# Two cross-attention layers with a mixture-of-experts block and a feed-forward network

A Trainium2 kernel in Tile, and a series of changes to it. Each change is traced through the code, then its result is given.

The kernel runs cross-attention layer 0, a routed expert block, cross-attention layer 1 and a feed-forward network over 2048 tokens in 16 tiles of 128. Most matmul operands are kept as pairs of fp16 halves, a high part and a low part, so that `mm3` recovers most of fp32 with three products. Each attention layer is a `Plan`: steps are entered with a slot and a rank, and `run` traces them slot by slot in rank order, which fixes each pinned engine's program order. During layer 0, `weight_steps` loads 24 expert weight blocks through ScalarE's DMA queue into `raw`, splits each with `high` on ScalarE and `low` on VectorE into `halves`, and stores the halves to the DRAM tile `wd`. Tile supplies the semaphores and gives each tile a slot of its tag at its first write.

## The inputs

The reference program's inputs, by name, type and shape:

~~~text
x: float32 [2, 1024, 256]
ctx_768: float32 [2, 154, 192]
g_xattn: float32 [2]
g_ffn: float32 [2]
L0_xattn_Wq: float32 [256, 1024]
L0_xattn_Wk: float32 [192, 1024]
L0_xattn_Wv: float32 [192, 1024]
L0_xattn_Wo: float32 [1024, 256]
L0_xattn_bo: float32 [256]
L0_ffn_W1: float32 [8, 256, 1024]
L0_ffn_b1: float32 [8, 1024]
L0_ffn_W2: float32 [8, 512, 256]
L0_ffn_b2: float32 [8, 256]
L0_ffn_Wr: float32 [256, 8]
L0_ffn_br: float32 [8]
L1_xattn_Wq: float32 [256, 1024]
L1_xattn_Wk: float32 [192, 1024]
L1_xattn_Wv: float32 [192, 1024]
L1_xattn_Wout: float32 [1024, 256]
L1_xattn_bout: float32 [256]
L1_ffn_cn_w1: float32 [256, 256]
L1_ffn_cn_b1: float32 [256]
L1_ffn_cn_w2: float32 [256, 128]
L1_ffn_cn_b2: float32 [128]
L1_ffn_cn_w3: float32 [128, 64]
L1_ffn_cn_b3: float32 [64]
L1_ffn_cn_w4: float32 [64, 1]
L1_ffn_cn_b4: float32 [1]
L1_ffn_gc_w1: float32 [256, 128]
L1_ffn_gc_b1: float32 [128]
L1_ffn_gc_w2: float32 [128, 64]
L1_ffn_gc_b2: float32 [64]
L1_ffn_gc_w3: float32 [64, 1]
L1_ffn_gc_b3: float32 [1]
L1_ffn_adaptive_range: float32 [1]
~~~

## The kernel

This version passes the check below. Parts that the changes do not touch are left out, as marked.

~~~python
import math
from contextlib import ExitStack
import numpy as np
import concourse.bacc as _bacc
import concourse.bass as bass
import concourse.tile as _tile
from concourse import mybir
from concourse._compat import with_exitstack
from concourse.bass_utils import run_bass_kernel_spmd
F32 = mybir.dt.float32
F16 = mybir.dt.float16
I32 = mybir.dt.int32
U32 = mybir.dt.uint32
AF = mybir.ActivationFunctionType
ALU = mybir.AluOpType
AX = mybir.AxisListType
PSUM = bass.MemoryType.PSUM
DRAM = bass.MemoryType.DRAM
P = 128
D = 256
NTOK = 2048
NT = NTOK // P
NB = 2
KEYS = 308
UNITS = 8
UPAD = 320
NCH = UNITS * UPAD // P
EPS = 1e-5
NE = 8
HID = 512
MT = 2 * NTOK // P + NE - 1
FGAP = 3
QTR = UNITS // 2
SX = 16.0
SW = 64.0
SP = 4096.0
SU = 64.0
class Ordered:
    def __init__(self, tc, engine):
        self.tc, self.engine = tc, engine
    def __getattr__(self, name):
        f = getattr(self.engine, name)
        def call(*a, **k):
            ins = f(*a, **k)
            self.tc.keep_in_program_order(ins)
            return ins
        return call
# ... lines 48 to 55 left out
class Plan:
    def __init__(self):
        self.slots, self.now, self.count = {}, -6, 0
    def at(self, slot, rank, f, *a):
        assert slot >= self.now
        self.slots.setdefault(slot, []).append((rank, self.count, f, a))
        self.count += 1
    def run(self):
        while self.slots:
            todo = self.slots.get(self.now, [])
            while todo:
                todo.sort(key=lambda e: e[:2])
                rank, _, f, a = todo.pop(0)
                f(*a)
            self.slots.pop(self.now, None)
            self.now += 1
class Kern:
    def __init__(self, ctx, tc, ins, out):
        self.ctx, self.tc, self.ins, self.out = ctx, tc, ins, out
        self.nc = self.pinned = Engines(tc)
    def free_order(self, on):
        self.nc = self.tc.nc if on else self.pinned
    def split_steps(self, hi, lo, src, scale, act=True):
        nc = self.nc
        def high():
            if act:
                nc.scalar.activation(hi, src, AF.Copy, scale=scale)
            else:
                nc.vector.tensor_scalar_mul(hi, src, scale)
        def low():
            nc.vector.scalar_tensor_tensor(lo, src, scale, hi, ALU.mult, ALU.subtract)
        return high, low
    def split(self, *a, **k):
        for f in self.split_steps(*a, **k):
            f()
    def mm3(self, ps, a, b, first=True, last=True):
        mm = self.nc.tensor.matmul
        mm(ps, a[0], b[0], start=first, stop=False)
        mm(ps, a[0], b[1], start=False, stop=False)
        mm(ps, a[1], b[0], start=False, stop=last)
    def consts(self):
        nc, tc, ins = self.nc, self.tc, self.ins
        cp = self.cp
        g = cp.tile([P, 4], F32, name="gates")
        nc.sync.dma_start(g[:, 0:2], ins["g_xattn"].broadcast_to([P, 2]))
        nc.sync.dma_start(g[:, 2:4], ins["g_ffn"].broadcast_to([P, 2]))
        self.tg = cp.tile([P, 4], F32, name="tgates")
        nc.scalar.activation(self.tg, g, AF.Tanh)
        self.tgu = cp.tile([P, 2], F32, name="tgu")
        nc.vector.tensor_scalar_mul(self.tgu, self.tg[:, 0:2], SU / (SX * SW))
    def layernorm(self, pool, xt, hl, tag="ln", bufs=3):
        nc = self.nc
        st = pool.tile([P, 6], F32, name=f"{tag}_st", bufs=bufs)
        mv = pool.tile([P, 2], F32, name=f"{tag}_mv", bufs=bufs)
        rs = pool.tile([P, 1], F32, name=f"{tag}_rs", bufs=bufs)
        xn = pool.tile([P, D], F32, name=f"{tag}_xn", bufs=bufs)
        def moments():
            nc.vector.bn_stats(st, xt)
            nc.vector.bn_aggr(mv, st)
            nc.gpsimd.tensor_scalar(rs, mv[:, 1:2], EPS, 1.0 / (SX * SX), ALU.add, ALU.mult)
            nc.gpsimd.tensor_tensor(rs, rs, self.nhalf, ALU.pow)
        def scale():
            nc.vector.tensor_scalar(xn, xt, mv[:, 0:1], rs, ALU.subtract, ALU.mult)
        def high():
            nc.scalar.copy(hl[:, 0:D], xn)
        def low():
            nc.gpsimd.tensor_tensor(hl[:, D : 2 * D], xn, hl[:, 0:D], ALU.subtract)
        return moments, scale, high, low
    def load_ctx(self, wpool):
        nc, pool = self.nc, self.cp
        cT = self.ins["ctxT"]
        a = wpool.tile([P, KEYS], F32, name="ctx_a")
        b = wpool.tile([P, KEYS], F32, name="ctx_b")
# ... lines 129 to 131 left out
        self.c1 = [pool.tile([P, KEYS], F16, name=f"c1_{i}") for i in range(2)]
        self.c2 = [pool.tile([P, KEYS], F16, name=f"c2_{i}") for i in range(2)]
        def convert():
            self.split(self.c1[0], self.c1[1], a, SX)
            self.split(self.c2[0], self.c2[1], b, SX)
        return convert
    def ctx_weight(self, pool, w, pair, tag, bufs):
        nc = self.nc
        s = slice(pair * D, (pair + 1) * D)
        a = pool.tile([P, D], F32, name="cw_a", bufs=2)
        b = pool.tile([P, D], F32, name="cw_b", bufs=2)
        nc.sync.dma_start(a, w[0:P, s])
        nc.sync.dma_start(b[0:64], w[P:192, s])
        nc.sync.dma_start(b[64:128], w[P:192, s])
        hi, lo, st = (pool.tile([P, D], F16, name=f"{tag}_{n}", bufs=bufs) for n in ("hi", "lo", "st"))
        def convert():
            nc.scalar.activation(hi, a, AF.Copy, scale=SW)
            nc.scalar.activation(st, b, AF.Copy, scale=SW)
            nc.vector.scalar_tensor_tensor(lo, a, SW, hi, ALU.mult, ALU.subtract)
            nc.vector.scalar_tensor_tensor(st[64:128], b[64:128], SW, st[64:128], ALU.mult, ALU.subtract)
        return (hi, lo, st), convert
    def ctx_project(self, o, w, i, k):
        mm = self.nc.tensor.matmul
        hi, lo, st = w
        s = slice(i * P, (i + 1) * P)
        mm(o, hi[:, s], self.c1[0][:, k], start=True, stop=False)
        mm(o, hi[:, s], self.c1[1][:, k], start=False, stop=False)
        mm(o, lo[:, s], self.c1[0][:, k], start=False, stop=False)
        mm(o, st[:, s], self.c2[0][:, k], start=False, stop=False)
        mm(o, st[0:64, s], self.c2[1][0:64, k], start=False, stop=True)
    def pair_jobs(self, dst, w, alloc, batch=None):
        sc = SX / (SX * SW)
        n = KEYS // 2
        ps = {}
        def at_unit(i):
            if isinstance(dst[1], int):
                return [t[:, 2 * dst[1] + i, :KEYS] for t in dst[0]]
            return [t[:, i, :KEYS] for t in dst]
        def project(i):
            ps[i] = alloc()
            self.ctx_project(ps[i][:, :KEYS], w(), i, slice(0, KEYS))
        def place(i):
            self.split(*at_unit(i), ps[i][:, :KEYS], sc)
        def project_b():
            ps[0] = alloc().rearrange("p (i k) -> p i k", i=2)
            for i in range(2):
                self.ctx_project(ps[0][:, i, :n], w(), i, slice(batch * n, (batch + 1) * n))
        def place_b():
            for h in range(2):
                r, k = slice(h * 64, h * 64 + 64), slice(h * n, h * n + n)
                self.split(*(t[r, :, k] for t in dst), ps[0][r, :, :n], sc)
        if batch is not None:
            return [(project_b, place_b)]
        return [(lambda: project(0), lambda: place(0)), (lambda: project(1), lambda: place(1))]
    def wo_pair(self, layer, pair, wpool, name, bufs):
        nc = self.nc
        wo = wpool.tile([P, 2, D], F32, name="wqo", bufs=2)
        nc.sync.dma_start(
            wo, self.ins[f"L{layer}_Wo"][pair * D : (pair + 1) * D].rearrange("(u p) d -> p u d", p=P)
        )
        wos = [wpool.tile([P, 2, D], F16, name=f"{name}_{i}", bufs=bufs) for i in range(2)]
        return wos, lambda: self.split(wos[0], wos[1], wo, SW)
    def u_jobs(self, layer, U, VT, wos, pair, alloc):
        nc = self.nc
        tg = self.tgu[:, layer : layer + 1]
        c0 = pair * 5
        jobs = []
        for cc, n in ((0, 2), (2, 1), (3, 2)):
            ps = {}
            def product(cc=cc, n=n, ps=ps):
                ps[0] = alloc()
                for i in range(n):
                    o = ps[0][:, i * D : (i + 1) * D]
                    r0 = (cc + i) * P
                    for j in range(2):
                        lo, hi = max(r0, j * UPAD), min(r0 + P, (j + 1) * UPAD)
                        if lo >= hi:
                            continue
                        k = slice(lo - j * UPAD, hi - j * UPAD)
                        self.mm3(o[lo - r0 : hi - r0], [v[:, j, k] for v in VT], [w[:, j, :] for w in wos()])
            def keep(cc=cc, n=n, ps=ps):
                dst = [t[:, c0 + cc : c0 + cc + n, :].rearrange("p c d -> p (c d)") for t in U]
                src = ps[0][:, : n * D]
                nc.scalar.activation(dst[0], src, AF.Copy, scale=tg)
                nc.vector.scalar_tensor_tensor(dst[1], src, tg, dst[0], ALU.mult, ALU.subtract)
            jobs.append((product, keep))
        return jobs
    def wq_pair(self, layer, ws, pair, wpool):
        nc = self.nc
        s = slice(pair * D, (pair + 1) * D)
        w = wpool.tile([P, 2, D], F32, name="wqo", bufs=2)
        nc.sync.dma_start(w, self.ins[f"L{layer}_Wq"][:, s].rearrange("(k p) d -> p k d", p=P))
        return lambda: self.split(ws[0][:, :, s], ws[1][:, :, s], w, SW)
    def open_arena(self, pool):
        self.W1 = [pool.tile([P, NE, 2, 2 * HID], F16, name=f"arena{k}") for k in range(2)]
        a, b = (t.rearrange("p e i h -> p (e i h)") for t in self.W1)
        n = [0, 0]
        def view(f, i, shape):
            size = math.prod(shape)
            v = f[:, n[i] : n[i] + size]
            n[i] += size
            names = "abcd"[: len(shape)]
            return v.rearrange(f"p ({' '.join(names)}) -> p {' '.join(names)}", **dict(zip(names, shape)))
        self.q = [[view(a, 0, (UNITS, 2 * P)) for _ in range(2)] for _ in range(2)]
# ... lines 236 to 239 left out
    def attention(self, layer, KT, U, wq, bo, get_x, put_x, pools, plan, load_x):
        nc = self.nc
        nb = len(KT)
        G = 2 if layer == 0 else 1
# ... lines 244 to 249 left out
        if not layer:
            self.nhalf = self.cp.tile([P, 1], F32, name="nhalf")
# ... lines 252 to 254 left out
        def prepare(t):
            blk, i = divmod(t, nblk)
            xT = self.xT[blk % 2]
            xt = xs[t] = get_x(t)
            hl = xp.tile([P, 2 * D], F16, name="xhl")
            steps = self.layernorm(xp, xt, hl)
            def turn():
                steps[3]()
                nc.sync.dma_start(xT[:, :, i * P : (i + 1) * P], hl, transpose=True)
                nc.gpsimd.tensor_tensor(xt, xt, bo, ALU.add)
            return (*steps[:3], turn)
        def project(blk, u0, n):
            xT, q = self.xT[blk % 2], self.q[blk % 2]
            ps = psp.tile([P, 512], F32, name="ps_q")
            for j in range(n):
                u = u0 + j
                for k in range(2):
                    self.mm3(
                        ps[:, j * D : (j + 1) * D],
                        [w[:, k, u * P : (u + 1) * P] for w in wq],
                        [xT[:, k, :], xT[:, 2 + k, :]],
                        first=k == 0,
                        last=k == 1,
                    )
            dst = [a[:, u0 : u0 + n, :].rearrange("p u t -> p (u t)") for a in q]
            return self.split_steps(dst[0], dst[1], ps[:, : n * D], SX / (SX * SW))
        def scores(t, g):
# ... lines 282 to 284 left out
            if g == 0:
                sms[t] = [pool.tile([P, UNITS * G], F32, name=n, bufs=3) for n in ("nm", "sm", "rc")]
            pss_t[t, g] = ps = pss.tile([P, 2, 512], F32, name="ps_s")
# ... lines 288 to 301 left out
        def exponent(t, g):
            nm, sm, rc = sms[t]
            ps = pss_t.pop((t, g))
            if g % 2 == 0:
                Es[t, g // 2] = pool.tile([P, UNITS // 2, KEYS], F32, name="E", bufs=3)
            E = Es[t, g // 2]
# ... lines 308 to 318 left out
        def normalize(t, h):
# ... lines 320 to 324 left out
            nc.gpsimd.tensor_tensor(Ev, Ev, rc[:, hs].unsqueeze(2).broadcast_to([P, 4 * G, keys]), ALU.mult)
        def high(t, h):
            f = nc.vector.tensor_copy if h and layer == 0 else nc.scalar.copy
            f(self.Pb[(2 * t + h) % 3][:, 0, :, :KEYS], Es[t, h])
        def low(t, h):
            Pt = self.Pb[(2 * t + h) % 3]
            e = nc.gpsimd if h and layer == 0 else nc.vector
            e.tensor_tensor(Pt[:, 1, :, :KEYS], Es.pop((t, h)), Pt[:, 0, :, :KEYS], ALU.subtract)
        def turn_p(t, h):
            i = (2 * t + h) % 3
            nc.sync.dma_start(
# ... lines 336 to 339 left out
        def weighted(t, g):
            b = t // (NT // NB) if nb == 2 else 0
            if g == 0:
                pos[t] = pso.tile([P, 512], F32, name="ps_o")
            po = pos[t]
            PT = self.PT[(2 * t + g // 2) % 3]
# ... lines 346 to 353 left out
            if g == 3:
                self.side = po[:, D:]
        def begin(t, slot):
            steps = prepare(t)
            steps[0]()
            at(slot + 3, 4, steps[1])
            at(slot + 4, 4, steps[2])
            at(slot + 6, 6, steps[3])
        def finish(t, slot):
            for d, rank, f in put_x(t, pos.pop(t)[:, :D], xs.pop(t)) or ():
                at(slot + d, rank, f)
        def start_q(blk, u, slot):
            hi, lo = project(blk, u, 1)
            at(slot + 1, 0.5, hi)
            at(slot + 1, 2.5, lo)
        def first_q(up):
            steps[up] = project(0, 2 * up, 2)
        def first_q_out(up):
            for f in steps.pop(up):
                f()
        steps = {}
        for t in range(NT):
            s = 4 * t
            for g in range(4):
# ... lines 378 to 380 left out
                at(s + 9 + g, 2, weighted, t, g)
            for h in range(2):
                e = s + 2 * h + 2
                at(e, 6, normalize, t, h)
                at(e + 2 - (h and not layer), 4.2, high, t, h)
                at(e + 3 - (h and not layer), 5 if h and not layer else 4, low, t, h)
                at(e + 3 - (h and not layer), 7, turn_p, t, h)
            at(s + 14, 3.5, finish, t, s + 14)
            if t % nblk == 0 and t + nblk < NT:
                for u in range(UNITS):
                    n = s + u + 1 if t else u // 2 + 4
                    at(n, 3, start_q, t // nblk + 1, u, n)
            if t >= 6:
                b = 4 * (t - 5) - 1 + layer
                at(b, 7, begin, t, b)
            if t >= 7:
                at(4 * (t - 6) - 1, 6, load_x, t)
        at(-1, 7, begin, 4, -1)
        at(1, 7, begin, 5, 1)
        for up in range(UNITS // 2):
            at(up - 1, 3.2, first_q, up)
            at(up - 1, 3.4, first_q_out, up)
        def prepare_pair(t):
            steps = [prepare(i) for i in (t, t + 1)]
            for f in zip(*steps):
                for g in f:
                    g()
        at(-5, 0, prepare_pair, 0)
        at(-1, 6, prepare_pair, 2)
    def gated_bias(self, name, gate, pool):
        nc = self.nc
        b = pool.tile([P, D], F32, name=f"gb_{name}")
        nc.sync.dma_start(b, self.ins[name].broadcast_to([P, D]))
        nc.vector.tensor_scalar_mul(b, b, self.tg[:, gate : gate + 1])
        return b
    def layer0_attention(self, x_in, x_out, xsd, wd, KT1, U1, right):
        nc, tc = self.nc, self.tc
        plan = Plan()
        with ExitStack() as es:
            pool = lambda n, b=1, s=es, **k: s.enter_context(tc.tile_pool(name=n, bufs=b, **k))
# ... lines 421 to 427 left out
            wk = pool("a0_work")
            stage = [ExitStack()]
            wp = pool("a0_w", s=stage[0])
            new_q = lambda: psp.tile([P, 512], F32, name="ps_q")
            new_o = lambda: pso.tile([P, 512], F32, name="ps_o")
            xin = {}
            def load_x(t):
                xin[t] = xp.tile([P, D], F32, name="xin", bufs=10)
                nc.sync.dma_start(xin[t], x_in[t * P : (t + 1) * P, :])
            def put_x(t, ps, xb):
                xo = xp.tile([P, D], F32, name="xo")
                nc.vector.scalar_tensor_tensor(xo, ps, 1.0 / (SP * SU), xb, ALU.mult, ALU.add)
                nc.sync.dma_start(x_out[t * P : (t + 1) * P, :], xo)
                return self.route_tile(t, xp, pso, xo, xsd)
            KT = [[p.tile([P, UNITS, KEYS], F16, name=f"KT{b}_{i}") for i in range(2)] for b, p in enumerate((k0, k1))]
            U = [[p.tile([P, NCH, D], F16, name=f"U{b}_{i}") for i in range(2)] for b, p in enumerate((k0, k1))]
            VT = [[wp.tile([P, 2, UPAD], F16, name=f"VT{b}_{i}") for i in range(2)] for b in range(2)]
            load_x(0)
            load_x(1)
            ctx_convert = self.load_ctx(wp)
            for t in (*KT[0], *VT[0], *VT[1]):
                nc.vector.memset(t, 0.0)
            at = plan.at
            W = {}
            def load_k(p):
                W["k", p] = self.ctx_weight(wp, self.ins["L0_Wk"], p, f"k{p}", 1)
                W["q", p] = self.wq_pair(0, self.wq0, p, wp)
            def convert_k(p):
                W["k", p][1]()
                W.pop(("q", p))()
            def load_v(p):
                W["v", p] = self.ctx_weight(wp, self.ins["L0_Wv"], p, f"v{p}", 1)
                W["o", p] = self.wo_pair(0, p, wp, f"wo{p}", 1)
            def convert_v(p):
                W["v", p][1]()
                W["o", p][1]()
            def k_job(p, b, alloc):
                return self.pair_jobs([t[:, 2 * p : 2 * p + 2] for t in KT[b]], lambda: W["k", p][0], alloc, b)[0]
            def v_job(p, b, alloc):
                return self.pair_jobs(VT[p % 2], lambda: W["v", p][0], alloc, b)[0]
            def u_jobs(p, b, alloc):
                return self.u_jobs(0, U[b], VT[p % 2], lambda: W["o", p][0], p, alloc)
            def vu_jobs(b, alloc):
                u = [u_jobs(p, b, alloc) for p in range(QTR)]
                v = [v_job(p, b, alloc) for p in range(QTR)]
                return [v[0], v[1], *u[0], v[2], *u[1], v[3], *u[2], *u[3]]
            self.consts()
            load_k(0)
            bo = self.gated_bias("L0_bo", 0, k1)
            load_x(2)
            load_x(3)
            load_k(1)
            at(-4, 0, ctx_convert)
            at(-3, 0, convert_k, 0)
            for p in range(QTR):
                product, keep = k_job(p, 0, new_q)
                at(p - 2 if p else -3, 3.3, product)
                if p < 3:
                    at(p - 1, 2.6, convert_k, p + 1)
                at(p - 1, 3.0, keep)
                if p > 1:
                    at(p - 4, 9, load_k, p)
                at(p - 1, 9.2, load_v, p)
                at(p, 4.5, convert_v, p)
            at(0, 9.5, self.moe_consts)
            n, last = 0, None
            for i, (product, keep) in enumerate(vu_jobs(0, new_o)):
                s = 2 + i * 7 // 16
                at(s, 3.5 + 0.02 * i, product)
                if last:
                    at(s, 3.51 + 0.02 * i, last)
                last = keep
            at(9, 2.6, last)
            late = vu_jobs(1, new_q) + [k_job(p, 1, new_q) for p in range(QTR)]
            for i, (product, keep) in enumerate(late):
                at(9 + i, 3.5, product)
                at(10 + i, 2.6, keep)
            early = 10 + len(late)
            def clear():
                for t in KT[1]:
                    nc.gpsimd.memset(t, 0.0)
            at(9, 9, clear)
            for t in range(4, 7):
                at(-2, 9, load_x, t)
            def next_stage():
                stage[0].close()
                stage[0] = ExitStack()
                stage[1:] = [pool("a0_stage", s=stage[0])]
            at(early, 9, next_stage)
            def weight_steps(src, dst, high, low):
                T = {}
                def load():
                    T["w"] = stage[1].tile(list(src.shape), F32, name="raw", bufs=2)
                    nc.scalar.dma_start(T["w"], src)
                    T["h"] = stage[1].tile([P, 2, *src.shape[1:]], F16, name="halves", bufs=3)
                def store():
                    nc.scalar.dma_start(dst, T["h"])
                at(max(high - 2, early), 9.5, load)
                at(high, 4, lambda: self.split_steps(T["h"][:, 0], T["h"][:, 1], T["w"], SW)[0]())
                at(low, 4, lambda: self.split_steps(T["h"][:, 0], T["h"][:, 1], T["w"], SW)[1]())
                at(low + 1, 3, store)
            slot = -(-early // 4) * 4
            for i in range(3 * NE):
                k, e = divmod(i, NE)
                if i < 2 * NE:
                    src = self.ins["L0_W1"][e, k * P : (k + 1) * P, :]
                else:
                    src = self.ins["L0_W2"][e].rearrange("(k p) d -> p k d", p=P)
                dst = wd[k, :, e]
                if k == 2:
                    dst = dst.rearrange("p i (k d) -> p i k d", d=D)
                weight_steps(src, dst, slot + 1 + i % 2, slot + 3 + i % 2)
                slot += 4 * (i % 2)
            def swap():
                kb.close()
                p = pool("k1", s=right, side="right")
                KT1[:] = [p.tile([P, UNITS, KEYS], F16, name=f"KT1_{i}") for i in range(2)]
                U1[:] = [p.tile([P, NCH, D], F16, name=f"U1_{i}") for i in range(2)]
            at(4 * (NT // NB - 1) + 8 + 3, 9, swap)
            VT1 = []
            def load_1(p):
                if p == 0:
                    stage.append(pool("a0_stage1", s=stage[0]))
                    VT1[:] = [stage[2].tile([P, 2, UPAD], F16, name=f"VT1_{i}") for i in range(2)]
                    for t in VT1:
                        nc.gpsimd.memset(t[:, :, KEYS:], 0.0)
                wp = stage[2]
                W["k", p] = self.ctx_weight(wp, self.ins["L1_Wk"], p, "k", 1)
                W["v", p] = self.ctx_weight(wp, self.ins["L1_Wv"], p, "v", 1)
                W["o", p] = self.wo_pair(1, p, wp, "wo", 1)
            def convert_1(p):
                W["k", p][1]()
                W["v", p][1]()
                W["o", p][1]()
            pending = [lambda: None]
            for p in range(QTR):
                s = 59 + 4 * p
                at(s, 9, load_1, p)
                at(s + 2, 4.5, convert_1, p)
                jobs = self.pair_jobs([KT1, p], lambda p=p: W["k", p][0], new_q)
                jobs += self.pair_jobs([VT1, 0], lambda p=p: W["v", p][0], new_q)
                jobs += self.u_jobs(1, U1, VT1, lambda p=p: W["o", p][0], p, new_q)
                for i, (product, keep) in enumerate(jobs):
                    n = s + 3 + i // 2
                    at(n, 3.6 + 0.02 * i, product)
                    at(n, 3.61 + 0.02 * i, pending[-1])
                    pending.append(keep)
            at(n + 1, 3.6, pending[-1])
            at(58, 3.6, self.route_half, 0, xp, new_q)
            self.attention(0, KT, U, self.wq0, bo, xin.pop, put_x, (wk, xp, psp, pss, pso), plan, load_x)
            for e in range(NE):
                at(65 + e, 9, lambda e=e: nc.sync.dma_start(self.W1[0][:, e], wd[0, :, e]))
            plan.run()
            stage[0].close()
    def layer1_attention(self, x1d, ysd, KT, U, wq, x3, o, sums):
        nc, tc = self.nc, self.tc
        plan = Plan()
        with ExitStack() as es:
            pool = lambda n, b=1, s=es, **k: s.enter_context(tc.tile_pool(name=n, bufs=b, **k))
            psp = pool("a1_psq", 2, space=PSUM)
            pss = pool("a1_pss", 2, space=PSUM)
            pso = pool("a1_pso", 2, space=PSUM)
            kp = pool("a1_k")
            xp = pool("a1_x", 2)
            wk = pool("a1_work")
            bo = self.gated_bias("L1_bo", 1, kp)
            xin = {}
            def load_x(t):
                x1 = xp.tile([P, D], F32, name="x1", bufs=7)
                nc.sync.dma_start(x1, x1d[t * P : (t + 1) * P, :])
                xin[t] = [x1]
                for k in range(2):
                    y = xp.tile([P, D], F32, name=f"yg{k}", bufs=7)
                    c = k * NT + t
                    nc.gpsimd.indirect_dma_start(
                        y, None, ysd, bass.IndirectOffsetOnAxis(self.slot[:, c : c + 1], 0)
                    )
                    xin[t].append(y)
            def get_x(t):
                x, *ys = xin.pop(t)
                for k, y in enumerate(ys):
                    xn = x3[:, t, :] if k else xp.tile([P, D], F32, name="xc")
                    nc.vector.scalar_tensor_tensor(xn, y, self.gate[:, k, t : t + 1], x, ALU.mult, ALU.add)
                    x = xn
                return x
            def put_x(t, ps, xb):
                nc.vector.scalar_tensor_tensor(x3[:, t, :], ps, 1.0 / (SP * SU), xb, ALU.mult, ALU.add)
                return self.ffn_tile(t, xp, pso, x3[:, t, :], o, sums)
            load_x(0)
            load_x(1)
            self.attention(1, [KT], [U], wq, bo, get_x, put_x, (wk, xp, psp, pss, pso), plan, load_x)
            for t in range(2, 7):
                plan.at(-3, t, load_x, t)
            plan.run()
    def moe_consts(self):
        nc, cp = self.nc, self.cp
        self.iota = cp.tile([P, P], F32, name="iota")
        nc.sync.dma_start(self.iota, self.ins["c_iota"])
        self.tok = cp.tile([P, NT], F32, name="tok")
        nc.sync.dma_start(self.tok, self.ins["c_tok"])
        self.tri = cp.tile([P, P], F16, name="tri")
        nc.sync.dma_start(self.tri, self.ins["c_tri"])
        self.tri8 = cp.tile([P, NE, NE], F32, name="tri8")
        nc.sync.dma_start(self.tri8, self.ins["c_tri8"])
        self.ones = cp.tile([P, P], F16, name="ones")
        nc.gpsimd.memset(self.ones, 1.0)
        self.br = cp.tile([P, NE], F32, name="br")
        nc.sync.dma_start(self.br, self.ins["L0_br"].broadcast_to([P, NE]))
        wr = cp.tile([P, 2, NE], F32, name="wr")
        nc.sync.dma_start(wr, self.ins["L0_Wr"].rearrange("(k p) e -> p k e", p=P))
        self.wr = [cp.tile([P, 2, NE], F16, name=f"wr{i}") for i in range(2)]
        self.split(self.wr[0], self.wr[1], wr, SW)
        self.logits = cp.tile([P, NT, NE], F32, name="logits")
        self.top = cp.tile([P, NT, NE], F32, name="top")
        self.topi = cp.tile([P, NT, NE], U32, name="topi")
    def side_ps(self, t, pso):
        return self.side if t + 3 < NT else pso.tile([P, 512], F32, name="ps_o")[:, D:]
    def route_tile(self, t, pool, pso, xt, xsd):
        nc = self.nc
        hl = pool.tile([P, 2 * D], F16, name="rhl")
        xT = pool.tile([P, 4, P], F16, name="rxT")
        steps = self.layernorm(pool, xt, hl, "rl", 2)
        ps_l = {}
        def turn():
            steps[3]()
            nc.sync.dma_start(xT, hl, transpose=True)
            nc.sync.dma_start(xsd[t * P : (t + 1) * P, :], hl)
# ... lines 655 to 664 left out
        def largest():
            ps = ps_l[0]
            lg = self.logits[:, t, :]
            nc.vector.scalar_tensor_tensor(lg, ps[:, :NE], 1.0 / (SX * SW), self.br, ALU.mult, ALU.add)
            nc.vector.max(self.top[:, t, :], lg)
            nc.vector.max_index(self.topi[:, t, :], self.top[:, t, :], lg)
        return tuple(zip((1, 2, 3, 4, 11, 12), (4, 4, 4, 6, 3, 4), (*steps[:3], turn, logits, largest)))
    def route_half(self, b, pool, alloc):
        nc, cp = self.nc, self.cp
        V = nc.vector
        HT = NT // NB
        ts = slice(b * HT, (b + 1) * HT)
        if b == 0:
            self.oh = cp.tile([P, 2, NT, NE], F32, name="r_oh")
            self.M = cp.tile([P, NT, NE], F16, name="r_M")
            self.rank = cp.tile([P, 2, NT], F32, name="r_rank")
            self.rhi = cp.tile([P, 2, NT], F32, name="r_hi")
            self.rlo = cp.tile([P, 2, NT], F32, name="r_lo")
        oh, M = self.oh[:, :, ts, :], self.M[:, ts, :]
        idx = pool.tile([P, 2, HT], F32, name="r_idx")
# ... lines 685 to 703 left out
        sel = pool.tile([P, 2, HT, NE], F32, name="r_sel")
# ... lines 705 to 708 left out
        ri = pool.tile([P, 2, HT], I32, name="r_i")
# ... lines 710 to 724 left out
    def route(self, pool, alloc):
        nc, cp = self.nc, self.cp
        V = nc.vector
        st = lambda n, shape, dt=F32: pool.tile(shape, dt, name=n)
# ... lines 729 to 773 left out
        self.source = cp.tile([P, MT], I32, name="source")
# ... lines 775 to 785 left out
        self.expert = cp.tile([P, MT], I32, name="expert")
# ... lines 787 to 789 left out
        self.slot = cp.tile([P, 2 * NT], I32, name="slot")
# ... lines 791 to 797 left out
        self.gate = cp.tile([P, 2, NT], F32, name="gate")
# ... lines 799 to 801 left out
    def experts(self, pool, psh, psy, W2, xsd, ysd):
        nc = self.nc
        W1 = self.W1
        ET = mybir.EngineType
        why = "the expert index is clamped to 0..7 when it is made"
        def row(w, e, *rest):
            return w[(slice(None), bass.ds(e, 1), *rest)].rearrange("p o f -> p (o f)")
        live = {}
        def fetch(j):
            xg = pool.tile([P, 2 * D], F16, name="xg", bufs=3)
# ... lines 812 to 821 left out
            bias = pool.tile([P, 2 * HID + D], F32, name="bias", bufs=5)
            nc.sync.dma_start(bias, self.ins["L0_b"][bass.ds(e, 1), :].broadcast_to([P, 2 * HID + D]))
            live[j] = {"xg": xg, "b": bias}
        def turn(j):
            L = live[j]
            L["xT"] = pool.tile([P, 4, P], F16, name="xgT", bufs=3)
            nc.sync.dma_start(L["xT"], L["xg"], transpose=True)
        def hidden(j):
            L = live[j]
# ... lines 831 to 838 left out
            for half in range(2):
                ps = L[half] = psh.tile([P, HID], F32, name=f"ps_h{half}")
# ... lines 841 to 849 left out
        def gate(j):
            L = live[j]
            a = pool.tile([P, HID], F32, name="m_a", bufs=2)
            nc.vector.scalar_tensor_tensor(a, L["b"][:, :HID], SX * SW, L[0], ALU.mult, ALU.add)
            sl = pool.tile([P, HID], F32, name="m_s", bufs=2)
            nc.scalar.activation(sl, a, AF.Silu, scale=1.0 / (SX * SW))
            g = L["g"] = pool.tile([P, HID], F32, name="m_g", bufs=2)
            nc.vector.scalar_tensor_tensor(g, L["b"][:, HID : 2 * HID], SX * SW, L[1], ALU.mult, ALU.add)
            nc.gpsimd.tensor_tensor(g, g, sl, ALU.mult)
        def high(j):
            L = live[j]
            hl = L["hl"] = pool.tile([P, 2, HID], F16, name="m_hl", bufs=2)
            nc.scalar.activation(hl[:, 0], L["g"], AF.Copy, scale=SX / (SX * SW))
        def low(j):
            L = live[j]
            hl = L["hl"]
            nc.vector.scalar_tensor_tensor(hl[:, 1], L["g"], SX / (SX * SW), hl[:, 0], ALU.mult, ALU.subtract)
            L["aT"] = pool.tile([P, 8, P], F16, name="m_aT", bufs=2)
            nc.sync.dma_start(L["aT"], hl.rearrange("p i h -> p (i h)"), transpose=True)
        def output(j):
            L = live[j]
            ps = L["y"] = psy.tile([P, 512], F32, name="ps_y")
# ... lines 872 to 879 left out
        def store(j):
            L = live.pop(j)
            y = pool.tile([P, D], F32, name="m_y", bufs=3)
            nc.vector.scalar_tensor_tensor(y, L["b"][:, 2 * HID :], SX * SW, L["y"][:, :D], ALU.mult, ALU.add)
            nc.sync.dma_start(ysd[j * P : (j + 1) * P, :], y)
# ... lines 885 to 898 left out
    def ffn_consts(self, pool, wpool):
        nc, ins = self.tc.nc, self.ins
        self.cn = {}
        w = wpool.tile([P, 2, 256], F32, name="cnr_w1")
        nc.sync.dma_start(w, ins["cn_w1"].rearrange("(k p) m -> p k m", p=P))
        self.cn["w1"] = [pool.tile([P, 2, 256], F16, name=f"cn_w1_{i}") for i in range(2)]
        self.split(*self.cn["w1"], w, SW)
        for n, kt, m in (("w2", 2, 128), ("w3", 1, 64)):
            self.cn[n] = pool.tile([P, kt, m], F32, name=f"cn_{n}")
            nc.sync.dma_start(self.cn[n], ins[f"cn_{n}"].rearrange("(k p) m -> p k m", p=P))
        w = wpool.tile([64, 1], F32, name="cnr_w4")
        nc.sync.dma_start(w, ins["cn_w4"])
        self.cn["w4"] = pool.tile([64, P], F32, name="cn_w4")
        nc.vector.tensor_copy(self.cn["w4"], w.broadcast_to([64, P]))
        self.gc = {}
        for n, kt, m in (("w1", 2, 128), ("w2", 1, 64)):
            self.gc[n] = pool.tile([P, kt, m], F32, name=f"gc_{n}")
            nc.sync.dma_start(self.gc[n], ins[f"gc_{n}"].rearrange("(k p) m -> p k m", p=P))
        w = wpool.tile([64, 1], F32, name="gcr_w3")
        nc.sync.dma_start(w, ins["gc_w3"])
        self.gc["w3"] = pool.tile([64, P], F32, name="gc_w3")
        nc.vector.tensor_copy(self.gc["w3"], w.broadcast_to([64, P]))
        for d, pre, cols in ((self.cn, "cn", (("b1", 2), ("b2", 1), ("b3", 0))), (self.gc, "gc", (("b1", 1), ("b2", 0)))):
            for n, k in cols:
                r = P if k else 64
                d[n] = pool.tile([r, max(k, 1)], F32, name=f"{pre}_{n}")
                nc.sync.dma_start(d[n], ins[f"{pre}_{n}"].rearrange("(k p) o -> p (k o)", p=r))
        for d, n, src in ((self.cn, "b4", "cn_b4"), (self.gc, "b3", "gc_b3")):
            d[n] = pool.tile([P, 1], F32, name=src)
            nc.sync.dma_start(d[n], ins[src].broadcast_to([P, 1]))
            nc.vector.tensor_scalar_mul(d[n], d[n], 0.5)
        self.sgn = pool.tile([P, 1], F32, name="sgn")
        nc.sync.dma_start(self.sgn, ins["c_sgn"])
        ar = pool.tile([P, 1], F32, name="ar")
        nc.sync.dma_start(ar, ins["adaptive_range"].broadcast_to([P, 1]))
        self.sar = pool.tile([P, 1], F32, name="sar")
        nc.vector.tensor_tensor(self.sar, ar, self.sgn, ALU.mult)
        self.slope = pool.tile([P, 1], F32, name="slope")
        nc.vector.tensor_scalar_mul(self.slope, self.sar, 0.3)
        self.ident = pool.tile([P, P], F32, name="ident")
        nc.sync.dma_start(self.ident, ins["c_ident"])
    def global_net(self, pool, psp, sums, A):
        nc, gc = self.nc, self.gc
        tile = lambda n, c=1: pool.tile([P, c], F32, name=n)
        m, h1, h2, th = tile("gc_m", 2), tile("gc_h1"), tile("gc_h2"), tile("gc_th")
        def mean():
            nc.vector.tensor_reduce(m, sums, AX.X, ALU.add)
            nc.vector.tensor_scalar_mul(m, m, 2.0 / (NTOK * SX))
        def first():
            ps = psp.tile([P, 512], F32, name="ps_f")
            for k in range(2):
                nc.tensor.matmul(ps[:, :1], gc["w1"][:, k, :], m[:, k : k + 1], start=k == 0, stop=k == 1)
            nc.scalar.activation(h1, ps[:, :1], AF.Gelu, bias=gc["b1"])
        def second():
            ps = psp.tile([P, 512], F32, name="ps_f")
            nc.tensor.matmul(ps[:64, :1], gc["w2"][:, 0, :], h1, start=True, stop=True)
            nc.scalar.activation(h2[:64], ps[:64, :1], AF.Gelu, bias=gc["b2"])
        def third():
            ps = psp.tile([P, 512], F32, name="ps_f")
            nc.tensor.matmul(ps[:, :1], gc["w3"], h2[:64], start=True, stop=True)
            nc.scalar.activation(th, ps[:, :1], AF.Tanh, bias=gc["b3"], scale=0.5)
        def finish():
            nc.vector.tensor_scalar_mul(th, th, 0.7)
            nc.vector.tensor_tensor(A, th, self.sar, ALU.mult)
            nc.vector.scalar_tensor_tensor(A, self.sgn, 0.1, A, ALU.mult, ALU.add)
        return mean, first, second, third, finish
    def ffn_tile(self, t, pool, pso, xt, o, sums):
        nc = self.nc
        st = pool.tile([P, 6], F32, name="f_st", bufs=4)
        mv = pool.tile([P, 2], F32, name="f_mv", bufs=4)
        rs = pool.tile([P, 1], F32, name="f_rs", bufs=4)
        xn = pool.tile([P, D], F32, name="f_xn")
        ps_t = {}
        def moments():
            nc.vector.bn_stats(st, xt)
            nc.vector.bn_aggr(mv, st)
            nc.gpsimd.tensor_scalar(rs, mv[:, 1:2], EPS, 1.0 / (SX * SX), ALU.add, ALU.mult)
            nc.gpsimd.tensor_tensor(rs, rs, self.nhalf, ALU.pow)
        def scale():
            nc.vector.tensor_scalar(xn, xt, mv[:, 0:1], rs, ALU.subtract, ALU.mult)
        def turn():
            ps = ps_t[0] = self.side_ps(t, pso)
            for k in range(2):
                nc.tensor.transpose(ps[:, k * P : (k + 1) * P], xn[:, k * P : (k + 1) * P], self.ident)
        def keep():
            blk, i = divmod(t, 4)
            for k in range(2):
                nc.scalar.activation(
                    o[blk][k][:, i * P : (i + 1) * P],
                    ps_t[0][:, k * P : (k + 1) * P],
                    AF.Copy,
                    accum_out=sums[:, k, t : t + 1],
                )
        return (0, 3.6, moments), (8, 4, scale), (11, 3, turn), (12, 4, keep)
    def ffn_cycle(self, pool, psp, o, A):
# ... lines 994 to 996 left out
        tile16 = lambda n: pool.tile([P, 512], F16, name=n)
        tile32 = lambda n, **k: pool.tile([P, 512], F32, name=n, **k)
        V = nc.vector
        def o_high():
            s["o"] = [(tile16(f"f_oh{k}"), tile16(f"f_ol{k}")) for k in range(2)]
            nc.scalar.copy(s["o"][0][0], o[0])
            V.tensor_copy(s["o"][1][0], o[1])
        def o_low():
            for k in range(2):
                V.tensor_tensor(s["o"][k][1], o[k], s["o"][k][0], ALU.subtract)
        def l1():
            s["p1"] = []
            for m in range(2):
                ps = psp.tile([P, 512], F32, name="ps_f")
# ... lines 1011 to 1015 left out
        def g1():
            s["h1"] = [tile32(f"f_a{m}") for m in range(2)]
            for m in range(2):
                nc.scalar.activation(s["h1"][m], s["p1"][m], AF.Gelu, bias=cn["b1"][:, m : m + 1], scale=sc)
        def l2():
            ps = s["p2"] = psp.tile([P, 512], F32, name="ps_f")
            for k in range(2):
                nc.tensor.matmul(ps, cn["w2"][:, k, :], s["h1"][k], start=k == 0, stop=k == 1)
        def g2():
            s["h2"] = tile32("f_b")
            nc.scalar.activation(s["h2"], s["p2"], AF.Gelu, bias=cn["b2"])
        def l3():
            ps = s["p3"] = psp.tile([P, 512], F32, name="ps_f")
            nc.tensor.matmul(ps[:64], cn["w3"][:, 0, :], s["h2"], start=True, stop=True)
        def g3():
            s["h3"] = tile32("f_c")
            nc.scalar.activation(s["h3"][:64], s["p3"][:64], AF.Gelu, bias=cn["b3"])
        def l4():
            ps = s["p4"] = psp.tile([P, 512], F32, name="ps_f")
            nc.tensor.matmul(ps, cn["w4"], s["h3"][:64], start=True, stop=True)
        def g4():
            s["th"] = tile32("f_th")
            nc.scalar.activation(s["th"], s["p4"], AF.Tanh, bias=cn["b4"], scale=0.5)
# ... lines 1039 to 1044 left out
        def c1():
            new = [tile32(f"f_o{k}", bufs=5) for k in range(2)]
            for k in range(2):
                V.tensor_tensor(new[k], o[k], s["d"][k], ALU.subtract if k else ALU.add)
            o[:] = new
        return o_high, o_low, l1, g1, l2, g2, l3, g3, l4, g4, c0, c1
    def ffn(self, pool, psp, o, sums, x3, out):
        nc = self.nc
        NBK = NTOK // 512
        A = {}
        gsteps = {}
        for b in range(NB):
            A[b] = pool.tile([P, 1], F32, name=f"gc_A{b}", bufs=1)
            gsteps[b] = self.global_net(pool, psp, sums[:, :, 8 * b : 8 * b + 8], A[b])
        g = pool.tile([P, 1], F32, name="f_g")
        nc.vector.tensor_scalar_mul(g, self.tg[:, 3:4], 1.0 / SX)
        def final(b, i):
            def f():
                ps = psp.tile([P, 512], F32, name="ps_f")
                for k in range(2):
                    nc.tensor.transpose(ps[:, k * P : (k + 1) * P], o[b][k][:, i * P : (i + 1) * P], self.ident)
                t = 4 * b + i
                y = pool.tile([P, D], F32, name="f_y", bufs=4)
                nc.vector.scalar_tensor_tensor(y, ps[:, :D], g, x3[:, t, :], ALU.mult, ALU.add)
                nc.sync.dma_start(out[t * P : (t + 1) * P, :], y)
            return f
# ... lines 1071 to 1092 left out
def kernel_body(ctx, tc, ins, out):
    k = Kern(ctx, tc, ins, out)
    k.cp = ctx.enter_context(tc.tile_pool(name="const", bufs=1))
    dp = ctx.enter_context(tc.tile_pool(name="dram", bufs=1, space=DRAM))
    x1d = dp.tile([NTOK, D], F32, name="x1d")
    xsd = dp.tile([NTOK, 2 * D], F16, name="xsd")
    ysd = dp.tile([MT * P, D], F32, name="ysd")
    wd = dp.tile([3, P, NE, 2, 2 * HID], F16, name="wd")
    KT1, U1, wq1 = [], [], []
    right = ExitStack()
    with ExitStack() as es:
        pool = lambda n, b=1, s=es, **a: s.enter_context(tc.tile_pool(name=n, bufs=b, **a))
        k.open_arena(ctx.enter_context(tc.tile_pool(name="arena", bufs=1)))
# ... lines 1106 to 1108 left out
        W2 = pool("w2").tile([P, NE, 2, 2 * HID], F16, name="W2")
        nc.sync.dma_start(W2, wd[2])
        wq1 += [
            right.enter_context(tc.tile_pool(name=f"wq1_{i}", bufs=1, side="right")).tile([P, 2, 1024], F16, name=f"wq1_{i}")
            for i in range(2)
        ]
        with ExitStack() as es2:
# ... lines 1116 to 1118 left out
            k.route(rp, lambda: psr.tile([P, 512], F32, name="ps_r"))
# ... lines 1120 to 1125 left out
    with ExitStack() as es:
        pool = lambda n, b=1, **a: es.enter_context(tc.tile_pool(name=n, bufs=b, **a))
        cpool = pool("ffn_c")
        x3 = cpool.tile([P, NT, D], F32, name="x3")
        sums = cpool.tile([P, 2, NT], F32, name="f_sums")
        with tc.tile_pool(name="ffn_raw", bufs=1) as wp:
            k.ffn_consts(cpool, wp)
        o = [[cpool.tile([P, 512], F32, name=f"f_o{b}_{i}") for i in range(2)] for b in range(4)]
# ... lines 1134 to 1137 left out
def const_inputs():
    p = np.arange(P)
    return {
        "c_iota": np.tile(p.astype(np.float32), (P, 1)),
# ... lines 1142 to 1145 left out
        "c_tri8": np.tile((np.arange(NE)[None, :] <= np.arange(NE)[:, None]).astype(np.float32), (P, 1, 1)),
    }
def kernel(x, ctx_768, g_xattn, g_ffn, **w):
# ... lines 1149 to 1175 left out
    ins = {
        n: nc.dram_tensor(f"in_{n}_dram", v.shape, mybir.dt.from_np(v.dtype), kind="ExternalInput").ap()
        for n, v in arrays.items()
    }
    out = nc.dram_tensor("out_0_dram", (NTOK, D), F32, kind="ExternalOutput").ap()
# ... lines 1181 to 1186 left out
~~~

## The check

Each version is built for the chip and then run in the instruction-level simulator with its race detector on. The run must end, and the outputs must be finite and agree with the reference within bounds. A version can fail by a data race (a PSUM bank conflict among them), a semaphore race, a deadlock, NaN or inf, wrong values, a read of memory that it has not written, or a refusal by the build. The simulator fills memory that was never written with NaN and refuses most reads of bytes that still belong to an earlier tile. Tile gives a tile its slot at its first write; tiles of one tag take their slots in the order in which the code first writes them, while other ready work may be reordered; a deadlock over slots is found when the kernel is built.

## Change 1, to the kernel above

This one passes the check and is taken as given; a later change starts from it.

~~~diff
--- before.py
+++ after.py
@@ -559,24 +559,23 @@
                 W["k", p][1]()
                 W["v", p][1]()
                 W["o", p][1]()
-            pending = [lambda: None]
+            def jobs_1(p):
+                jobs = self.pair_jobs([t[:, 2 * p : 2 * p + 2] for t in KT1], lambda: W["k", p][0], new_q)
+                jobs += self.pair_jobs(VT1, lambda: W["v", p][0], new_q)
+                jobs += self.u_jobs(1, U1, VT1, lambda: W["o", p][0], p, new_q)
+                for product, keep in jobs:
+                    product()
+                    keep()
             for p in range(QTR):
-                s = 59 + 4 * p
+                s = slot + 2 + 3 * p
                 at(s, 9, load_1, p)
                 at(s + 2, 4.5, convert_1, p)
-                jobs = self.pair_jobs([KT1, p], lambda p=p: W["k", p][0], new_q)
-                jobs += self.pair_jobs([VT1, 0], lambda p=p: W["v", p][0], new_q)
-                jobs += self.u_jobs(1, U1, VT1, lambda p=p: W["o", p][0], p, new_q)
-                for i, (product, keep) in enumerate(jobs):
-                    n = s + 3 + i // 2
-                    at(n, 3.6 + 0.02 * i, product)
-                    at(n, 3.61 + 0.02 * i, pending[-1])
-                    pending.append(keep)
-            at(n + 1, 3.6, pending[-1])
+                at(s + 3, 3.6, jobs_1, p)
             at(58, 3.6, self.route_half, 0, xp, new_q)
             self.attention(0, KT, U, self.wq0, bo, xin.pop, put_x, (wk, xp, psp, pss, pso), plan, load_x)
-            for e in range(NE):
-                at(65 + e, 9, lambda e=e: nc.sync.dma_start(self.W1[0][:, e], wd[0, :, e]))
+            def reload():
+                nc.sync.dma_start(self.W1[0], wd[0])
+            at(66, 9, reload)
             plan.run()
             stage[0].close()
     def layer1_attention(self, x1d, ysd, KT, U, wq, x3, o, sums):
~~~

## Change 2, on top of change 1

~~~diff
--- before.py
+++ after.py
@@ -161,17 +161,14 @@
         mm(o, st[0:64, s], self.c2[1][0:64, k], start=False, stop=True)
     def pair_jobs(self, dst, w, alloc, batch=None):
         sc = SX / (SX * SW)
+        hi, lo = dst
         n = KEYS // 2
         ps = {}
-        def at_unit(i):
-            if isinstance(dst[1], int):
-                return [t[:, 2 * dst[1] + i, :KEYS] for t in dst[0]]
-            return [t[:, i, :KEYS] for t in dst]
         def project(i):
             ps[i] = alloc()
             self.ctx_project(ps[i][:, :KEYS], w(), i, slice(0, KEYS))
         def place(i):
-            self.split(*at_unit(i), ps[i][:, :KEYS], sc)
+            self.split(hi[:, i, :KEYS], lo[:, i, :KEYS], ps[i][:, :KEYS], sc)
         def project_b():
             ps[0] = alloc().rearrange("p (i k) -> p i k", i=2)
             for i in range(2):
@@ -179,7 +176,7 @@
         def place_b():
             for h in range(2):
                 r, k = slice(h * 64, h * 64 + 64), slice(h * n, h * n + n)
-                self.split(*(t[r, :, k] for t in dst), ps[0][r, :, :n], sc)
+                self.split(hi[r, :, k], lo[r, :, k], ps[0][r, :, :n], sc)
         if batch is not None:
             return [(project_b, place_b)]
         return [(lambda: project(0), lambda: place(0)), (lambda: project(1), lambda: place(1))]
@@ -517,21 +514,22 @@
             def weight_steps(src, dst, high, low):
                 T = {}
                 def load():
-                    T["w"] = stage[1].tile(list(src.shape), F32, name="raw", bufs=2)
+                    T["w"] = stage[1].tile(list(src.shape), F32, name="raw", bufs=4)
                     nc.scalar.dma_start(T["w"], src)
                     T["h"] = stage[1].tile([P, 2, *src.shape[1:]], F16, name="halves", bufs=3)
                 def store():
                     nc.scalar.dma_start(dst, T["h"])
-                at(max(high - 2, early), 9.5, load)
+                at(max(high - 5, early), 9.5, load)
                 at(high, 4, lambda: self.split_steps(T["h"][:, 0], T["h"][:, 1], T["w"], SW)[0]())
                 at(low, 4, lambda: self.split_steps(T["h"][:, 0], T["h"][:, 1], T["w"], SW)[1]())
                 at(low + 1, 3, store)
             slot = -(-early // 4) * 4
             for i in range(3 * NE):
-                k, e = divmod(i, NE)
+                e, k = divmod(i, 2)
                 if i < 2 * NE:
                     src = self.ins["L0_W1"][e, k * P : (k + 1) * P, :]
                 else:
+                    e, k = i - 2 * NE, 2
                     src = self.ins["L0_W2"][e].rearrange("(k p) d -> p k d", p=P)
                 dst = wd[k, :, e]
                 if k == 2:
@@ -544,17 +542,17 @@
                 KT1[:] = [p.tile([P, UNITS, KEYS], F16, name=f"KT1_{i}") for i in range(2)]
                 U1[:] = [p.tile([P, NCH, D], F16, name=f"U1_{i}") for i in range(2)]
             at(4 * (NT // NB - 1) + 8 + 3, 9, swap)
+            at(slot + 1, 9, next_stage)
             VT1 = []
             def load_1(p):
+                wp = stage[1]
                 if p == 0:
-                    stage.append(pool("a0_stage1", s=stage[0]))
-                    VT1[:] = [stage[2].tile([P, 2, UPAD], F16, name=f"VT1_{i}") for i in range(2)]
+                    VT1[:] = [wp.tile([P, 2, UPAD], F16, name=f"VT1_{i}") for i in range(2)]
                     for t in VT1:
                         nc.gpsimd.memset(t[:, :, KEYS:], 0.0)
-                wp = stage[2]
-                W["k", p] = self.ctx_weight(wp, self.ins["L1_Wk"], p, "k", 1)
-                W["v", p] = self.ctx_weight(wp, self.ins["L1_Wv"], p, "v", 1)
-                W["o", p] = self.wo_pair(1, p, wp, "wo", 1)
+                W["k", p] = self.ctx_weight(wp, self.ins["L1_Wk"], p, "k", 2)
+                W["v", p] = self.ctx_weight(wp, self.ins["L1_Wv"], p, "v", 2)
+                W["o", p] = self.wo_pair(1, p, wp, "wo", 2)
             def convert_1(p):
                 W["k", p][1]()
                 W["v", p][1]()
~~~

The change unpacks `dst` directly, deepens `raw` to four buffers with earlier loads, interleaves the `L0_W1` halves by expert, and stages layer 1's weights in a pool reopened by `next_stage`. Two things are to be checked: whether each `raw` load's slot is released by work ahead of it in ScalarE's order, and whether the last `halves` store is issued before `next_stage` closes the pool.

With `j = i // 2` and `r = i % 2`, `high` stands at slot 33 + 4j + r and `low` two slots later. `high` reads `raw` on ScalarE and `low` on VectorE. Loads 0 to 3, at slots 30, 30, 32 and 33, fill four free slots. Load i from 4 on stands at 28 + 4j + r, rank 9.5, and takes the slot of tile i − 4, whose `high` is at 25 + 4j + r and `low` at 27 + 4j + r. Both precede the load, so no step that frees the slot queues behind it.

The loop leaves `slot` at 80. Store 23 is at slot 81 rank 3 and the new `next_stage` at slot 81 rank 9. `load_1` starts at 82 and reads the reopened `stage[1]`. The pools take 28 and then 20.5 KiB per partition, where 20 + 15.5 KiB were open together.

Even `i` below 16 now fill `wd[0]`; the last, `i` = 14, stores at slot 64, before `reload` at 66. Every `pair_jobs` caller passes two items, so `hi, lo = dst` unpacks.

Verdict: it passes the check.

Result: the version passed the check.

## Change 3, to the kernel above

~~~diff
--- before.py
+++ after.py
@@ -522,7 +522,7 @@
                     T["h"] = stage[1].tile([P, 2, *src.shape[1:]], F16, name="halves", bufs=3)
                 def store():
                     nc.scalar.dma_start(dst, T["h"])
-                at(max(high - 2, early), 9.5, load)
+                at(max(high - 5, early), 9.5, load)
                 at(high, 4, lambda: self.split_steps(T["h"][:, 0], T["h"][:, 1], T["w"], SW)[0]())
                 at(low, 4, lambda: self.split_steps(T["h"][:, 0], T["h"][:, 1], T["w"], SW)[1]())
                 at(low + 1, 3, store)
~~~

The change issues each staged weight load up to five slots before its `high` step instead of two, leaving `raw` at two buffers and `halves` at three. Two things are to be checked: whether the `raw` slot each load waits for is released by steps that do not follow that load in ScalarE's program order, and whether each `halves` slot is stored before its next tile's first write.

`late` has 20 entries, so `early` is 30 and `slot` starts at 32. `high` 0 and 1 stand at slots 33 and 34, `low` 0 and 1 at 35 and 36. Loads 0 and 1 fall at slot 30 and take both `raw` slots. Load 2 falls at 37 − 5 = 32. It is `nc.scalar.dma_start(T["w"], src)`, and the Trainium skill's page "DMA: Bandwidth & Descriptors" says that a DMA's wait is made on the issuing sequencer, here ScalarE's.

Tile 0's slot comes free only after `high` 0, a ScalarE activation, and `low` 0, a VectorE step that also reads the half `high` 0 writes. `high` 0 is issued at slot 33, after load 2, and `Ordered` passes each instruction to `keep_in_program_order`. So load 2 waits for `low` 0, `low` 0 waits for `high` 0, and `high` 0 stands behind load 2. Tile 1 offers no way out, since `high` 1 is behind load 2 too.

For `halves`, store 0 at slot 36 precedes `high` 3 at 38, and store 1 at 37 precedes `high` 4 at 41. That place holds, but ScalarE never gets past load 2.

Verdict: it deadlocks.

Result: the version deadlocked.

~~~text
DeadlockException: Deadlock detected!
Tile cw_a_4049 (needed by I-4051, InstDMACopy from kernel.py::143) is waiting for a slot of tag 'cw_a' (without tag= or offset=, a tile's tag is its name) of pool 'a0_stage1' (bufs=2); all of that tag's slots are held by cw_a_3818, cw_a_3826.
Tile cw_b_4050 (needed by I-4052, InstDMACopy from kernel.py::144) is waiting for a slot of tag 'cw_b' (without tag= or offset=, a tile's tag is its name) of pool 'a0_stage1' (bufs=2); all of that tag's slots are held by cw_b_3819, cw_b_3827.
Tile xin_2525 (needed by I-2526, InstDMACopy from kernel.py::436) is waiting for a slot of tag 'xin' (without tag= or offset=, a tile's tag is its name) of pool 'a0_x' (bufs=10); all of that tag's slots are held by xin_1087, xin_1324, xin_1566, xin_1802, xin_2065, xin_224, xin_226, xin_2305, xin_617, xin_865.
[cut]
~~~

## Change 4, on top of change 2

~~~diff
--- before.py
+++ after.py
@@ -519,7 +519,7 @@
                     T["h"] = stage[1].tile([P, 2, *src.shape[1:]], F16, name="halves", bufs=3)
                 def store():
                     nc.scalar.dma_start(dst, T["h"])
-                at(max(high - 5, early), 9.5, load)
+                at(max(high - 2, early), 9.5, load)
                 at(high, 4, lambda: self.split_steps(T["h"][:, 0], T["h"][:, 1], T["w"], SW)[0]())
                 at(low, 4, lambda: self.split_steps(T["h"][:, 0], T["h"][:, 1], T["w"], SW)[1]())
                 at(low + 1, 3, store)
~~~

The change issues each staged weight load two slots before its `high` step instead of up to five, leaving `raw` at four buffers. Two things are to be checked: whether the `raw` slot each load waits for is released by steps ahead of that load in ScalarE's program order, and whether every load and its later `store` use the `stage[1]` pool before `next_stage` closes it.

With `j = i // 2` and `r = i % 2`, `high` is at slot 33 + 4j + r, `low` at 35 + 4j + r, and the load now at 31 + 4j + r, rank 9.5. Loads 0 to 3, at slots 31, 32, 35 and 36, take the four `raw` slots without a wait. Load i from 4 on needs the slot of tile i − 4. That tile is read by `high` on ScalarE at 25 + 4j + r and by `low` on VectorE at 27 + 4j + r, rank 4. Both are issued four or more slots before the load, so its wait on ScalarE holds back nothing that would free the slot.

The first `next_stage`, at slot 30 rank 9, opens the pool before load 0 at 31. The loop leaves `slot` at 80. The last load, for `i` = 23, is at slot 76 and its `store` at slot 81 rank 3. The closing `next_stage` is at slot 81 rank 9, and `Plan.run` sorts a slot by rank, so every use of the old pool is issued first.

Verdict: it passes the check.

Result: the version passed the check.

## Change 5, on top of change 2

~~~diff
--- before.py
+++ after.py
@@ -514,7 +514,7 @@
             def weight_steps(src, dst, high, low):
                 T = {}
                 def load():
-                    T["w"] = stage[1].tile(list(src.shape), F32, name="raw", bufs=4)
+                    T["w"] = stage[1].tile(list(src.shape), F32, name="raw", bufs=2)
                     nc.scalar.dma_start(T["w"], src)
                     T["h"] = stage[1].tile([P, 2, *src.shape[1:]], F16, name="halves", bufs=3)
                 def store():
~~~

The change reduces `raw` from four buffers to two and leaves each load up to five slots before its `high` step. Two things are to be checked: whether the `raw` slot each load needs is released by `high` and `low` steps that do not queue behind that load on ScalarE, and whether each `halves` slot is stored before its next tile's first write.

`raw` now has two slots, and `max(high - 5, early)` with `early` = 30 puts loads 0 and 1 at slot 30, where they take both. Load 2 has its `high` at 37, so it stands at slot 32, rank 9.5, as a DMA issued from ScalarE. `high` 0 and `high` 1, both `nc.scalar.activation`, stand at slots 33 and 34; `low` 0 and `low` 1 on VectorE at 35 and 36.

A slot is released when a tile's last reader, `low`, has run, and `low` takes as operand the half that `high` wrote. ScalarE meets load 2 before either `high`. `Ordered` keeps program order, and the Trainium skill's page "PSUM — Partial Sum Buffer" calls ScalarE's queue strict FIFO. Load 2 therefore waits for `low` 0 or `low` 1, each of these waits for its `high`, and both `high` steps wait behind load 2.

`halves` has three slots: store 0 at 36 precedes `high` 3 at 38, and store 2 at 40 precedes `high` 5 at 42. These would hold, but ScalarE stops at load 2 with zero `raw` slots free, and every later ScalarE step of the plan stops with it.

Verdict: it deadlocks.

Result: the version deadlocked.

~~~text
DeadlockException: Deadlock detected!
Tile xin_2525 (needed by I-2526, InstDMACopy from kernel.py::433) is waiting for a slot of tag 'xin' (without tag= or offset=, a tile's tag is its name) of pool 'a0_x' (bufs=10); all of that tag's slots are held by xin_1087, xin_1324, xin_1566, xin_1802, xin_2065, xin_224, xin_226, xin_2305, xin_617, xin_865.
Tile raw_2361 (needed by I-2362, InstDMACopy from kernel.py::44) is waiting for a slot of tag 'raw' (without tag= or offset=, a tile's tag is its name) of pool 'a0_stage' (bufs=2); all of that tag's slots are held by raw_2256, raw_2259.
Tile ps_s_2427 (needed by I-2428, InstMatmult from kernel.py::44) is waiting for a slot of tag 'ps_s' (without tag= or offset=, a tile's tag is its name) of pool 'a0_pss' (bufs=2); all of that tag's slots are held by ps_s_2324, ps_s_2370.
[cut]
~~~
